# A change to a kernel

A Trainium2 kernel in raw Bass. Each change is traced through the code before it is run; then its result is given, and at the end why.

## The reference

~~~python
import numpy as np
import jax
import jax.numpy as jnp
def _softmax(x, axis=-1):
    return jax.nn.softmax(x, axis=axis)
def _gelu(x):
    return jax.nn.gelu(x, approximate=True)
def _silu(x):
    return jax.nn.silu(x)
def _sigmoid(x):
    return jax.nn.sigmoid(x)
def _layernorm(x, axis=-1, eps=1e-05):
    m = jnp.mean(x, axis=axis, keepdims=True)
    v = jnp.var(x, axis=axis, keepdims=True)
    return (x - m) / jnp.sqrt(v + eps)
def _scatter_add(tgt, idx, src, axis=0):
    return tgt.at[idx].add(src)
def _segment_sum(src, seg, n):
    return jax.ops.segment_sum(src, seg, n)
kernel_name = 'mk_seq_preln_d1_jaxref_r4_96f8ed'
def setup_inputs(seed: int=0):
    np.random.seed(seed)
    _w = jnp.asarray
    def _L0_attn_setup():
        import jax, jax.numpy as jnp
        import numpy as np
        B, T, D = (2, 512, 256)
        H = 16
        HD = D // H
        WINDOW = 128
        N_GLOBAL = 1
        SCALE = 1.0 / np.sqrt(HD)
        def _attend_mask(T):
            idx = jnp.arange(T)
            dist = jnp.abs(idx[:, None] - idx[None, :])
            attend = dist <= WINDOW
            glb = idx < N_GLOBAL
            attend = attend | glb[:, None] | glb[None, :]
            return attend
        key = jax.random.key(seed)
        ks = jax.random.split(key, 5)
        scale_w = 1.0 / np.sqrt(D)
        return {'x': jax.random.normal(ks[0], (B, T, D), dtype=jnp.float32), 'Wq': jax.random.normal(ks[1], (D, D), dtype=jnp.float32) * scale_w, 'Wk': jax.random.normal(ks[2], (D, D), dtype=jnp.float32) * scale_w, 'Wv': jax.random.normal(ks[3], (D, D), dtype=jnp.float32) * scale_w, 'Wo': jax.random.normal(ks[4], (D, D), dtype=jnp.float32) * scale_w}
    _L0_attn_in = _L0_attn_setup()
    def _L0_ffn_setup():
        import jax, jax.numpy as jnp
        import numpy as np
        def _bitlinear(x, w_latent):
            scale = jax.lax.stop_gradient(jnp.clip(jnp.mean(jnp.abs(w_latent), axis=1, keepdims=True), 1e-05, None))
            tern = jnp.clip(jnp.round(w_latent / scale), -1.0, 1.0)
            w = w_latent + jax.lax.stop_gradient(tern - w_latent)
            return x @ (w * scale).T
        key = jax.random.key(seed)
        ks = jax.random.split(key, 6)
        dim, hidden, rank = (256, 1024, 16)
        B, S = (4, 1024)
        x = jax.random.normal(ks[0], (B, S, dim), dtype=jnp.float32)
        w_fc = 0.02 * jax.random.normal(ks[1], (hidden, dim), dtype=jnp.float32)
        w_proj = 0.02 * jax.random.normal(ks[2], (dim, hidden), dtype=jnp.float32)
        u = 0.02 * jax.random.normal(ks[3], (hidden, rank), dtype=jnp.float32)
        v = 0.02 * jax.random.normal(ks[4], (rank, dim), dtype=jnp.float32)
        fast_b = jax.random.normal(ks[5], (rank, rank), dtype=jnp.float32)
        gate = jnp.float32(0.05)
        return {'x': x, 'fast_b': fast_b, 'w_fc': w_fc, 'w_proj': w_proj, 'u': u, 'v': v, 'gate': gate}
    _L0_ffn_in = _L0_ffn_setup()
    _d = {'L0_attn_x': _L0_attn_in['x'], 'L0_attn_Wq': _L0_attn_in['Wq'], 'L0_attn_Wk': _L0_attn_in['Wk'], 'L0_attn_Wv': _L0_attn_in['Wv'], 'L0_attn_Wo': _L0_attn_in['Wo'], 'L0_ffn_fast_b': _L0_ffn_in['fast_b'], 'L0_ffn_w_fc': _L0_ffn_in['w_fc'], 'L0_ffn_w_proj': _L0_ffn_in['w_proj'], 'L0_ffn_u': _L0_ffn_in['u'], 'L0_ffn_v': _L0_ffn_in['v'], 'L0_ffn_gate': _L0_ffn_in['gate']}
    _x0 = _d['L0_attn_x']
    _d['L0_attn_x'] = jax.random.normal(jax.random.fold_in(jax.random.key(seed), 1), (4, 2048, 256), dtype=_x0.dtype)
    del _x0
    return _d
def reference(L0_attn_x, L0_attn_Wq, L0_attn_Wk, L0_attn_Wv, L0_attn_Wo, L0_ffn_fast_b, L0_ffn_w_fc, L0_ffn_w_proj, L0_ffn_u, L0_ffn_v, L0_ffn_gate):
    def _L0_attn_ref(x, Wq, Wk, Wv, Wo):
        import jax, jax.numpy as jnp
        import numpy as np
        B, T, D = (2, 512, 256)
        H = 16
        HD = D // H
        WINDOW = 128
        N_GLOBAL = 1
        SCALE = 1.0 / np.sqrt(HD)
        def _attend_mask(T):
            idx = jnp.arange(T)
            dist = jnp.abs(idx[:, None] - idx[None, :])
            attend = dist <= WINDOW
            glb = idx < N_GLOBAL
            attend = attend | glb[:, None] | glb[None, :]
            return attend
        Bb, Tt, Dd = x.shape
        q = (x @ Wq.T).reshape(Bb, Tt, H, HD).transpose(0, 2, 1, 3)
        k = (x @ Wk.T).reshape(Bb, Tt, H, HD).transpose(0, 2, 1, 3)
        v = (x @ Wv.T).reshape(Bb, Tt, H, HD).transpose(0, 2, 1, 3)
        attend = _attend_mask(Tt)
        logits = jnp.einsum('bhqd,bhkd->bhqk', q, k) * SCALE
        logits = jnp.where(attend[None, None, :, :], logits, -jnp.inf)
        weights = jax.nn.softmax(logits, axis=-1)
        weights = jnp.nan_to_num(weights)
        out = jnp.einsum('bhqk,bhkd->bhqd', weights, v)
        out = out.transpose(0, 2, 1, 3).reshape(Bb, Tt, Dd)
        return out @ Wo.T
    def _L0_ffn_ref(x, fast_b, w_fc, w_proj, u, v, gate):
        import jax, jax.numpy as jnp
        import numpy as np
        def _bitlinear(x, w_latent):
            scale = jax.lax.stop_gradient(jnp.clip(jnp.mean(jnp.abs(w_latent), axis=1, keepdims=True), 1e-05, None))
            tern = jnp.clip(jnp.round(w_latent / scale), -1.0, 1.0)
            w = w_latent + jax.lax.stop_gradient(tern - w_latent)
            return x @ (w * scale).T
        h = _bitlinear(x, w_fc) + gate * (x @ v.T @ fast_b.T @ u.T)
        r = jnp.maximum(h, 0.0)
        return _bitlinear(r * r, w_proj)
    x = L0_attn_x
    x = x + _L0_attn_ref(_layernorm(x, axis=-1), L0_attn_Wq, L0_attn_Wk, L0_attn_Wv, L0_attn_Wo)
    x = x + _L0_ffn_ref(_layernorm(x, axis=-1), L0_ffn_fast_b, L0_ffn_w_fc, L0_ffn_w_proj, L0_ffn_u, L0_ffn_v, L0_ffn_gate)
    return x
_drawn_inputs = setup_inputs
def setup_inputs(seed=0):
    import zlib
    import numpy as np
    out = dict(_drawn_inputs(seed))
    spreads = {}
    factors = {'L0_ffn_fast_b': 8.0, 'L0_ffn_u': 8.0, 'L0_ffn_v': 8.0}
    for name, (base, spread) in spreads.items():
        noise = np.random.default_rng([zlib.crc32(name.encode()), seed]).standard_normal(out[name].shape)
        drawn = base * np.exp(spread * noise) if base else spread * noise
        out[name] = jnp.asarray(drawn.astype(out[name].dtype))
    for name, factor in factors.items():
        out[name] = (out[name] * factor).astype(out[name].dtype)
    return out
~~~

## The kernel

This version passes the check below. Parts that the changes do not touch are left out, as marked.

~~~python
from contextlib import ExitStack
import numpy as np
import concourse.bass as bass
from concourse import mybir
ACT = mybir.ActivationFunctionType
ALU = mybir.AluOpType
AX = mybir.AxisListType
F32 = mybir.dt.float32
F32R = mybir.dt.float32r
BF16 = mybir.dt.bfloat16
P = 128
B, T, D = 4, 2048, 256
H, HD = 16, 16
HID = 1024
RANK = 16
MH = HID // P
N = B * T
KT = D // P
GT = 512
TB = GT // P
G = N // GT
# ... lines 22 to 36 left out
NQ = 4
UPG = H // NQ
# ... lines 39 to 41 left out
Q_BUFS = 6
# ... lines 43 to 54 left out
        self.ring, self.turn = g % 4, g // 4
# ... lines 56 to 69 left out
class Norm:
    def __init__(self, nc, ctx, name, outer=None, powers=0):
        self.powers = powers
        def sb(n, shape):
            return ctx.enter_context(nc.sbuf_tensor(f"{name}_{n}", shape, F32))
# ... lines 75 to 85 left out
        self.s_step, self.s_sd, self.s_back, self.s_shift, self.s_scaled, self.s_power = (
            (outer or ctx).enter_context(nc.semaphore(f"{name}_{n}")) for n in ("step", "sd", "back", "shift", "scaled", "power"))
# ... lines 88 to 186 left out
        ins = pe.matmul(out, lhs_lo[k], rhs_hi[k], start=False, stop=(k == n - 1))
# ... lines 188 to 202 left out
def stage_project(nc, x, attn_w, q_dram, k_dram, va_dram, o_dram, weights, sh):
    NB, QR, VS = T // P, 32, VROW + VW
    with ExitStack() as ctx:
        def sb(name, shape, dt=F32):
            return ctx.enter_context(nc.sbuf_tensor(f"p_{name}", shape, dt))
        def sem(name):
            return ctx.enter_context(nc.semaphore(f"p_{name}"))
# ... lines 210 to 229 left out
        ident = sb("ident", [P, P])
# ... lines 231 to 241 left out
        banks = [ctx.enter_context(nc.psum_tensor(f"p_bank{i}", [P, GT], F32)) for i in range(8)]
        t_bank, qk_bank, v_bank = banks[0:2], banks[2:6], banks[6:8]
        w_bank, x0_bank = (banks[2], banks[4], banks[6]), banks[7]
        c_bank = x0_bank[:, P:2 * P]
        turn_bank, over_bank, sum_bank, total_bank = banks[0], banks[1], banks[2], banks[3]
# ... lines 247 to 253 stand in the diff
        s_chi, s_clo = sem("c_hi"), sem("c_lo")
        s_x = [sem(f"x_in{i}") for i in range(4)]
        s_t, s_hi, s_lo = sem("turned"), sem("xt_hi"), sem("xt_lo")
# ... lines 257 to 278 left out
        def _(sp):
            sp.dma_start(x0[:], x[:, 0:1, :].rearrange("b a d -> (b a) d")).then_inc(s_x0, DMA)
            def load_x(q):
                sp.dma_start(xb[:, q.ring], x_v[bass.ds(q.g, 1)].rearrange("a p t d -> (a p) t d")
                             ).then_inc(s_x[q.ring], DMA)
# ... lines 284 to 290 left out
            def body(at):
# ... lines 292 to 296 left out
                if (q := at(LP)) and q.g == G - 2:
                    sp.wait_ge(s_t, G * KT)
# ... lines 299 to 313 left out
            sp.wait_ge(s_v, G * TB)
            for n in range(1, PRELOADED):
                sh.load_unit(sp, Unit(n), q_dram, k_dram)
            for par in range(2):
                sp.wait_ge(s_qout[par], DMA * STORES * (G // 2))
                sp.wait_ge(s_kout[par], DMA * STORES * (G // 2))
            sp.wait_ge(s_vstored, DMA * G)
# ... lines 321 to 323 left out
        def _(pool):
# ... lines 325 to 328 left out
            pool.memset(va[:, :, 0:VROW].rearrange("p n (h e) -> p n h e", e=VW)[:, :, :, HD:VW], 1.0
                        ).then_inc(s_ones, 1)
# ... lines 331 to 367 left out
                        own_mask()
            sweep(body, LP)
# ... lines 370 to 377 stand in the diff
                pe.wait_ge(s_w[w], DMA)
                for k in range(KT):
                    for m in range(KT):
                        ins = pe.transpose(w_bank[w][:, k * D + m * P:k * D + m * P + P],
                                           w_in[:, w, m, k * P:k * P + P], ident[:])
                ins.then_inc(s_wt, 1)
            def idle_products(bank, count):
                for n in range(count):
                    pe.matmul(bank[:, 0:P], ones[:], ones[:], start=True, stop=True)
# ... lines 387 to 413 left out
            def body(at):
                def turn():
                    if q := at(LT):
                        pe.wait_ge(norm.s_scaled, q.g + 1)
                        for k in range(KT):
                            wait(pe, s_lo, (q.g - 1) * KT + k + 1)
# ... lines 420 to 424 left out
                if q:
                    pe.wait_ge(s_lo, q.g * KT + KT)
# ... lines 427 to 440 left out
                if q:
# ... lines 442 to 446 left out
                    for t in range(TB):
                        wait(pe, s_vout, q.g * TB + t - 1)
                        cut = slice(t * P, (t + 1) * P)
                        three_pass(pe, v_bank[t % 2][:, 0:D + H], [a[:, cut] for a in xh], [a[:, cut] for a in xl],
# ... lines 451 to 455 left out
            for i in range(LP, G + LP):
# ... lines 457 to 479 stand in the diff
            act.activation(x0_sd[:], x0_ve[:], ACT.Sqrt).then_inc(s_x0sd, 1)
            def w_high(w):
                act.wait_ge(s_wt, w + 1)
                for k in range(KT):
                    for m in range(KT):
                        ins = act.activation(head_columns(wt_hi[:, w, k], m), head_rows(w_bank[w][:, k * D:(k + 1) * D], m),
                                             ACT.Copy)
                ins.then_inc(s_whi, 1)
            def body(at):
# ... lines 489 to 499 left out
                def v(b):
                    act.wait_ge(s_v, q.g * TB + b + 1)
                    act.activation(va[:, bass.ds(q.g * TB + b, 1), :].rearrange("p a (h e) -> p (a h) e", e=VW)
                                   [:, :, 0:HD],
                                   v_bank[b % 2][:, 0:D + H].rearrange("p (h e) -> p h e", e=HD),
                                   ACT.Copy).then_inc(s_vout, 1)
# ... lines 506 to 528 left out
                if t and t.g == 0:
                    act.wait_ge(s_wlo, 1)
                    act.activation(wq_t[:].rearrange("p k n -> p (k n)"), w_bank[0][:], ACT.Copy).then_inc(s_whi, 1)
                if t:
                    wait(act, s_v, (t.g - 2) * TB + TB)
                    for k in range(KT):
                        act.wait_ge(s_t, t.g * KT + k + 1)
                        act.activation(xt_hi[:, t.par, k, :], t_bank[k][:], ACT.Copy).then_inc(s_hi, 1)
                if q:
                    mid(0)
                    high(3)
                    if q.g == 0:
                        act.wait_ge(s_ones, 1)
# ... lines 542 to 552 left out
            norm.root_eps(act, Group(1))
            w_high(1)
# ... lines 555 to 565 stand in the diff
            dve.memset(norm.eps[:], EPS)
            dve.wait_ge(s_x0, DMA)
# ... lines 568 to 594 left out
            def body(at):
# ... lines 596 to 620 left out
                if first:
                    dve.wait_ge(s_x[n.ring], (n.turn + 1) * DMA)
# ... lines 623 to 631 left out
                if t:
                    for k in range(KT):
                        dve.wait_ge(s_hi, t.g * KT + k + 1)
                        dve.tensor_tensor(xt_lo[:, t.par, k, :], t_bank[k][:],
                                          xt_hi[:, t.par, k, :].bitcast(F32), ALU.subtract).then_inc(s_lo, 1)
# ... lines 637 to 670 left out
            for i in range(LP, G + LP):
                step(body, i)
            dve.wait_ge(s_vout, G * TB)
            token_maxima(B - 1).then_inc(s_rv, 1)
            dve.wait_ge(s_rpe, 1)
            dve.tensor_reduce(m_neg[:], turn_bank[0:B * H, 0:P], AX.X, ALU.max, negate=True).then_inc(s_rv, 1)
            dve.wait_ge(s_rv, 2)
            dve.tensor_scalar(m_diag[:], ident[0:B * H, 0:B * H], m_neg[:, 0:1], None, ALU.mult).then_inc(s_rv, 1)
            dve.wait_ge(s_rpe, 2)
            for b in range(B):
                ins = dve.tensor_tensor(w0[:, b], s0_of[:, b],
# ... lines 682 to 689 stand in the diff
            dve.wait_ge(s_rv, 5)
            dve.scalar_tensor_tensor(out=picked[:].rearrange("p h e -> p (h e)"), in0=sum_bank[:, 0:VROW],
# ... lines 692 to 694 left out
            dve.tensor_copy(row[:], total_bank[0:B, 0:VROW].rearrange("b (h e) -> b h e", h=H)[:, :, 0:HD]
                            ).then_inc(s_rv, 1)
class Unit:
    def __init__(self, n):
        self.n, self.i = n, n % UPB
        self.gi, self.hq, self.batch = self.i // UPG, n % UPG, n // UPB
        self.g, self.gpar = n // UPG, n // UPG % 2
        self.p0, self.q, self.upar, self.uhalf = n % P0_BUFS, n % Q_BUFS, n % 2, n // 2
# ... lines 703 to 720 left out
L_MAX, L_SHIFT, L_SCORE, L_SUM, L_OUT = 2, 3, 5, 6, 7
# ... lines 722 to 730 left out
class Weights:
    WORDS = 4 * KT * HID // 2 + 2 * KT * D + HID + 2 * KT * P + 2 * D + MH
    def __init__(self, nc, outer, wo, fast_b, w_fc, w_proj, u, v, gate):
        def sem(name):
            return outer.enter_context(nc.semaphore(f"w_{name}"))
        with ExitStack() as place:
            def sb(name, shape, dt=F32R):
                return place.enter_context(nc.sbuf_tensor(f"w_{name}", shape, dt))
            sb("ahead", [P, NQ * KROW // 2 + Q_BUFS * NQ * GT // 2])
            self.w1_t, self.w2_t = sb("w1_t", [P, KT, HID]), sb("w2_t", [P, MH, D])
# ... lines 741 to 746 left out
        self.s_pt, self.s_pc, self.s_lo = sem("turned"), sem("copied"), sem("low")
        self.s_u, self.s_mag, self.s_fill = sem("u"), sem("mag"), sem("fill")
    def begin_early(self, nc, ctx):
# ... lines 750 to 759 stand in the diff
        self.below = sb("below", [P, D])
        self.mag1, self.half1, self.nhalf1 = sb("mag1", [P, MH]), sb("half1", [P, MH]), sb("nhalf1", [P, MH])
        self.mag2, self.half2, self.nhalf2 = sb("mag2", [P, KT]), sb("half2", [P, KT]), sb("nhalf2", [P, KT])
        self.inv1 = sb("inv1", [P, MH])
# ... lines 764 to 771 stand in the diff
            if g == 2:
                sp.dma_start(self.w1_in[:], self.w_fc.rearrange("(m p) k -> p m k", p=P)).then_inc(self.s_w1in, DMA)
# ... lines 774 to 779 left out
                sp.dma_start(self.fb_t[:], self.fast_b.rearrange("a b -> b a")).then_inc(self.s_in, DMA)
            if g == 7:
# ... lines 782 to 788 stand in the diff
        elif i == self.SCALES1:
            self.dve_scales(dve, self.mag1, self.half1, self.nhalf1, D, 4, 0)
            dve.reciprocal(self.inv1[:], self.mag1[:]).then_inc(self.s_dve, 1)
        elif i == self.U:
# ... lines 793 to 798 left out
        elif i == self.U + 1:
# ... lines 800 to 805 left out
        elif i == self.SUMS2 or i == self.SUMS2 + 2:
            self.dve_sums(dve, self.w2_in, self.s_w2in, self.mag2, (i - self.SUMS2) // 2, 1)
        elif i == self.SCALES2:
            self.dve_scales(dve, self.mag2, self.half2, self.nhalf2, HID, KT, self.DONE1)
        elif i == self.SCALES2 + 2:
            dve.wait_ge(self.s_dve, self.DONE2)
# ... lines 812 to 822 stand in the diff
                         self.s_tern2, MH + n)
    def dve_sums(self, dve, w, landed, mag, m, count):
# ... lines 825 to 844 left out
    def dve_low(self, dve):
# ... lines 846 to 850 left out
        dve.tensor_scalar(self.v_low[:], self.ring[1][:, 0:KT * RANK].rearrange("p (k r) -> p k r", k=KT),
                          self.gate_c[:, 0:1], None, ALU.mult).then_inc(self.s_lo, 1)
        dve.wait_ge(self.s_fill, 2)
        dve.wait_ge(self.s_lo, 1)
# ... lines 855 to 857 left out
        dve.tensor_copy(self.v_t[:, :, 1, 32:32 + RANK], self.v_low[:]).then_inc(self.s_lo, 1)
        dve.wait_ge(self.s_lo, 2)
        dve.tensor_tensor(self.v_t[:, :, 0, 32:32 + RANK], self.v_low[:],
                          self.v_t[:, :, 0, 0:RANK].bitcast(F32), ALU.subtract).then_inc(self.s_lo, 1)
        dve.wait_ge(self.s_pc, 1)
        dve.tensor_tensor(self.wo_lo[:].rearrange("p k n -> p (k n)"), self.ring[0][:],
                          self.wo_hi[:].bitcast(F32).rearrange("p k n -> p (k n)"), ALU.subtract).then_inc(self.s_lo, 1)
    def pe_wo(self, pe):
        pe.wait_ge(self.s_in, self.SMALL * DMA)
        for k in range(KT):
            for m in range(KT):
                ins = pe.transpose(self.ring[0][:, k * D + m * P:k * D + m * P + P],
                                   self.wo_in[:, m, k * P:k * P + P], self.ident[:])
        ins.then_inc(self.s_pt, 1)
        for k in range(KT):
            ins = pe.matmul(self.ring[1][:, k * RANK:(k + 1) * RANK], self.v_in[:, k * P:k * P + P], self.fb_t[:],
                            start=True, stop=True)
        ins.then_inc(self.s_pt, 1)
# ... lines 876 to 899 stand in the diff
                                   self.w2_in[:, m, (2 * n + i) * P:(2 * n + i + 1) * P], self.ident[:])
        ins.then_inc(self.s_pt, 1)
    def pe_mag(self, pe):
        pe.wait_ge(self.s_mag, 1)
        pe.wait_ge(self.s_pc, 8)
        for c in range(2):
            for m in range(KT):
                ins = pe.matmul(self.ring[0][:, c * D + m * P:c * D + m * P + P], self.ones[:], self.mag_diag[:, m, :],
                                start=True, stop=True)
        ins.then_inc(self.s_pt, 1)
    def act_wo(self, act):
        act.wait_ge(self.s_pt, 1)
        act.activation(self.wo_hi[:].rearrange("p k n -> p (k n)"), self.ring[0][:], ACT.Copy).then_inc(self.s_pc, 1)
# ... lines 913 to 919 stand in the diff
    def act_w2(self, act, n):
# ... lines 921 to 927 stand in the diff
class Shared:
    def __init__(self, nc, outer, ctx, row, band, weights_words):
        def sb(name, shape, dt=F32):
            return ctx.enter_context(nc.sbuf_tensor(f"e_{name}", shape, dt))
        def sem(name):
            return outer.enter_context(nc.semaphore(f"e_{name}"))
        self.nc, self.row, self.band = nc, row, band
        with ExitStack() as place:
            def over(name, shape, dt=F32):
                return place.enter_context(nc.sbuf_tensor(f"f_{name}", shape, dt))
            fill = NQ * KROW // 2 - 4 * TB * D
            self.o_rows = over("o", [P, 2, TB, D])
            self.ot_hi, self.ot_lo = over("o_t_hi", [P, KT, GT], F32R), over("o_t_lo", [P, KT, GT], F32R)
# ... lines 941 to 962 left out
        self.ident = sb("ident", [P, P])
# ... lines 964 to 972 left out
        self.banks = [psum[:, i, :] for i in range(8)]
        self.score = [psum[:, 0:2, :].rearrange("p a n -> p (a n)"), psum[:, 2, :]]
        self.sum_bank, self.turn = self.banks[4], [self.banks[i] for i in (3, 5, 6, 7)]
# ... lines 976 to 979 left out
        self.s_load, self.s_row0 = [sem(f"qk_in{i}") for i in range(Q_BUFS)], sem("row0_out")
        self.s_band, self.s_zero, self.s_ones = sem("band"), sem("zero"), [sem(f"ones{q}") for q in range(UPG)]
# ... lines 982 to 984 left out
    def keep(self, nc, ctx):
        ctx.enter_context(nc.sbuf_tensor("e_place", [P, self.words], F32))
# ... lines 987 to 1008 left out
    def pool_band(self, pool, tri):
# ... lines 1010 to 1017 left out
        for side, col in ((0, 0), (1, WINDOW - SUB)):
            pool.wait_ge(self.s_band, 2 + side * QUADS)
# ... lines 1020 to 1027 stand in the diff
    def dve_sums_turned(self, dve, u):
        dve.wait_ge(self.s_sum, u.n + 1)
        wait(dve, self.s_den, u.n - 1)
        wait(dve, self.s_num, u.n - 1)
        dve.transpose(self.turned[:, u.upar].rearrange("p b e -> p (b e)"), self.sum_bank).then_inc(self.s_turned, 1)
# ... lines 1033 to 1035 left out
def stage_attend(nc, outer, block, q_dram, k_dram, va_dram, o_dram, sh, weights, feed):
    with ExitStack() as ctx:
        def sb(name, shape, dt=F32):
            return ctx.enter_context(nc.sbuf_tensor(f"a_{name}", shape, dt))
        def sem(name):
            return outer.enter_context(nc.semaphore(f"a_{name}"))
        kt, qw, ident, turned, p0, t0, den, rden, num, ob = (
            sh.kt, sh.qw, sh.ident, sh.turned, sh.p0, sh.t0, sh.den, sh.rden, sh.num, sh.ob)
        vw = sb("v", [P, 2, TB + 2, VROW])
        v0 = sb("v0", [P, 2, UPG * VW])
# ... lines 1046 to 1049 left out
        d0 = sb("d0", [P, 2, TILES])
        rest = sb("max_rest", [P, SUB])
# ... lines 1052 to 1058 stand in the diff
        s_row = [sem("row0"), sem("row1")]
        s_tile, s_m = sem("tile"), sem("m")
# ... lines 1061 to 1064 left out
        s_d0, s_p0 = sem("d0"), sem("p0")
# ... lines 1066 to 1082 left out
        def _(sp):
            def body(at):
                if (u := at(L_SHIFT)) and u.last:
                    if u.n < Q_BUFS:
                        sp.wait_ge(s_zero, u.n + 1)
# ... lines 1088 to 1092 left out
                if (u := at(L_SHIFT)) and u.hq == 0:
                    wait(sp, s_sum, u.n - UPG)
# ... lines 1095 to 1098 left out
                if (u := at(L_SHIFT)) and u.gi == 0 and u.hq == 0:
                    wait(sp, s_t0, (u.batch - 1) * UPB)
                    for j in range(QUADS):
                        sp.dma_start(v0[j * SUB:(j + 1) * SUB, u.batch % 2],
                                     va_dram[bass.ds(u.batch * T, 1), j * UPG * VW:(j + 1) * UPG * VW]
                                     .to_broadcast((SUB, UPG * VW))).then_inc(s_v0[u.batch % 2], DMA)
                if (u := at(0)) and u.n >= PRELOADED:
                    wait(sp, s_score, (u.n - Q_BUFS) * CHUNKS + CHUNKS)
# ... lines 1107 to 1122 left out
        def _(pool):
            identity(pool, ident[:], s_ident)
            pool.memset(gate0[:], 1.0).then_inc(s_gate0, 1)
            pool.wait_ge(s_gate0, 1)
            pool.memset(gate0[:, 0:QUADS], 0.0).then_inc(s_gate0, 1)
            pool.wait_ge(s_gate0, 2)
# ... lines 1129 to 1138 stand in the diff
                first, sign = ((CUT_AHEAD, 1), (CUT_BEHIND, -1))[side]
                blocks = pe_w[:, u.upar].rearrange("p (a c q) -> p a c q", a=2, q=P)[:, half, first::CUT_STEP, :]
# ... lines 1141 to 1143 left out
            def body(at):
                um, us, uo = at(L_SHIFT), at(L_SCORE), at(L_OUT)
                if um and um.last:
                    pool.wait_ge(s_high, um.pair + 1)
                    wait(pool, s_low, um.pair)
                    pool.tensor_tensor(rest[:], mt[:], shift[:, um.ppar, HIGH, :], ALU.subtract).then_inc(s_rest, 1)
# ... lines 1150 to 1155 left out
                if um and um.last:
                    pool.wait_ge(s_mid, um.pair + 1)
                    pool.tensor_tensor(shift[:, um.ppar, LOW, :], rest[:], shift[:, um.ppar, MID, :], ALU.subtract
                                       ).then_inc(s_low, 1)
                if us:
                    pool.wait_ge(s_p0, us.n + 1)
                    if us.gi == 0:
                        pool.tensor_tensor(p0[:, us.p0], p0[:, us.p0], gate0[:], ALU.mult).then_inc(s_gate, 1)
                        pool.wait_ge(s_gate, us.batch * UPG + us.hq + 1)
# ... lines 1165 to 1169 left out
                if um:
                    pool.wait_ge(s_tile_read, um.n * TILES + TILES)
                    wait(pool, s_p0, um.n - 1)
                    pool.tensor_tensor(d0[:, um.upar].rearrange("p (t j) -> p t j", j=QUADS), key0_scores(um),
                                       mx[:, um.ppar, um.upar * TILES:(um.upar + 1) * TILES].rearrange("p (t j) -> p t j", j=QUADS), ALU.subtract
                                       ).then_inc(s_d0, 1)
# ... lines 1176 to 1186 left out
                if us:
                    if us.n == UNITS - 1:
# ... lines 1189 to 1194 stand in the diff
            def body(at):
                ux, us, up = at(L_MAX), at(L_SCORE), at(L_SUM)
                def max_tile(j):
                    if not ux:
                        return
                    if j == 0:
                        pe.wait_ge(s_load[ux.q], sh.loaded(ux))
                    wait(pe, s_tile_read, ux.n * TILES + j + 1 - TURN_BANKS)
                    start, lo, hi = keys_of(ux.gi, j)
                    for h in range(NQ):
                        ins = pe.matmul(sh.tile_bank(j)[h * SUB:(h + 1) * SUB, lo:hi],
                                        qw[ux.q][0:SLOT_ROWS, h, j * SUB:(j + 1) * SUB],
                                        kt[ux.hq][0:SLOT_ROWS, h, start + lo:start + hi], start=True, stop=True)
                    ins.then_inc(s_tile, 1)
                def score_bank(n):
# ... lines 1210 to 1212 left out
                    if n == 0:
                        if us.n == 0:
                            pe.wait_ge(s_init, 3)
                        if us.n < UPG:
                            pe.wait_ge(s_ones[us.hq], 1)
# ... lines 1218 to 1233 left out
                def sum_block(o):
# ... lines 1235 to 1242 left out
                    if in_group(up.gi, kb):
                        third, col, _, qb, m = [x for x in SCORE_TILES if x[2] == kb][0]
                        for j in range(NQ):
                            c0 = j * HEAD_COLS + third * GT + col * P
                            h = j * UPG + up.hq
                            ins = pe.matmul(sum_bank[32 * j:32 * j + VW, qb * P:(qb + m) * P],
# ... lines 1249 to 1252 left out
                            ins.then_inc(s_sum, 1)
                for _, n in BEFORE_TILES:
# ... lines 1255 to 1269 stand in the diff
                        else:
                            sum_block(n)
# ... lines 1272 to 1282 left out
        def _(act):
            act.wait_ge(s_ident, 2)
# ... lines 1285 to 1296 stand in the diff
                    feed.act_o_high(act, Group(1))
                if um and um.last:
                    act.wait_ge(s_m, um.pair + 1)
                    wait(act, s_row[um.ppar], um.phalf * DMA * SHIFT_ROWS)
                    act.activation(shift[:, um.ppar, HIGH, :], mt[:], ACT.Copy).then_inc(s_high, 1)
                for c in range(CHUNKS):
# ... lines 1303 to 1308 left out
                    if um and um.last and c == 2:
                        act.wait_ge(s_rest, um.pair + 1)
                        act.activation(shift[:, um.ppar, MID, :], rest[:], ACT.Copy).then_inc(s_mid, 1)
                    if um and c == CHUNKS - 1:
                        act.wait_ge(s_d0, um.n + 1)
                        wait(act, s_den, um.n + 1 - P0_BUFS)
                        act.activation(p0[:, um.p0], d0[:, um.upar, :], ACT.Exp).then_inc(s_p0, 1)
# ... lines 1316 to 1323 stand in the diff
            march(body, L_OUT)
        @block.vector
        def _(dve):
            dve.wait_ge(sh.s_band, BAND_DONE)
            def body(at):
                ux, um, us, uo = at(L_MAX), at(L_SHIFT), at(L_SCORE), at(L_OUT)
                if um and um.last:
                    dve.wait_ge(s_tile_read, um.n * TILES + TILES)
                    wait(dve, s_rest, um.pair)
                    dve.transpose(mt[:], mx[:, um.ppar, :]).then_inc(s_m, 1)
                if uo and uo.n < UNITS - 2:
                    sh.dve_sums_turned(dve, uo)
                    if not ux:
                        sh.dve_denominators(dve, uo)
                for j in range(TILES):
                    if ux:
                        start, lo, hi = keys_of(ux.gi, j)
                        bank, place = sh.tile_bank(j), masked_place(ux, j)
                        if j == 0:
                            wait(dve, s_d0, ux.n - 1)
                        if j == TILES - QUADS:
                            wait(dve, s_d0, ux.n)
                        dve.wait_ge(s_tile, ux.n * TILES + j + 1)
                        dve.tensor_tensor_reduce(
                            out=masked[:, place + lo:place + hi], in0=bank[:, lo:hi],
                            in1=band[:, lo:hi], scale=1.0, scalar=NEG, op0=ALU.add, op1=ALU.max,
                            accum_out=mx[:, ux.ppar, ux.upar * TILES + j:ux.upar * TILES + j + 1]).then_inc(s_tile_read, 1)
# ... lines 1351 to 1368 left out
class Feed:
    def __init__(self, nc, ctx, x, o_dram, sh, weights, out):
        def sem(name):
            return ctx.enter_context(nc.semaphore(f"f_{name}"))
        self.sh, self.w = sh, weights
        self.scaled = ctx.enter_context(nc.sbuf_tensor("f_scaled", [P, 2, 2 * D], F32))
        self.norm = Norm(nc, ctx, "n2", powers=1)
        banks = sh.banks
# ... lines 1377 to 1383 left out
        self.s_xt, self.s_hi, self.s_lo = sem("xn_turned"), sem("xt_hi"), sem("xt_lo")
# ... lines 1385 to 1395 left out
        sh = self.sh
# ... lines 1397 to 1408 left out
    def load_x(self, sp, q):
        if q.g == 0:
            sp.wait_ge(self.sh.s_score, (UNITS - 2) * CHUNKS)
        wait(sp, self.s_out[q.ring], q.turn * DMA)
        sp.dma_start(self.sh.x_rows[:, q.ring], self.x_v[q.g]).then_inc(self.s_xin[q.ring], DMA)
    def store_attention(self, sp):
        sh = self.sh
# ... lines 1416 to 1419 left out
    def store_last(self, sp, q):
        for c in range(2):
            sp.wait_ge(self.s_fin, q.g * KT + c + 1)
            sp.dma_start(self.out_v[q.g][:, 2 * c:2 * c + 2], self.sh.x_rows[:, q.ring, 2 * c:2 * c + 2]
                         ).then_inc(self.s_out[q.ring], DMA)
    def store(self, sp, q):
        sp.wait_ge(self.s_fin, q.g * KT + KT)
        sp.dma_start(self.out_v[q.g], self.sh.x_rows[:, q.ring]).then_inc(self.s_out[q.ring], DMA)
    def pe_turn_o(self, pe, q, z=None):
# ... lines 1429 to 1433 left out
        for k in range(KT):
            wait(pe, self.s_lo, (q.g - 2) * KT + k + 1)
# ... lines 1436 to 1441 left out
    def pe_turn_norm(self, pe, q):
        pe.wait_ge(self.norm.s_scaled, q.g + 1)
        for k in range(KT):
            if q.g < G - 1:
                pe.wait_ge(self.s_otc, (q.g + 1) * KT + k + 1)
            else:
                pe.wait_ge(self.s_lo, (q.g - 1) * KT + k + 1)
# ... lines 1449 to 1453 left out
        w, sh = self.w, self.sh
# ... lines 1455 to 1465 left out
    def pe_low_rank(self, pe, q):
        w, sh = self.w, self.sh
        pe.wait_ge(self.s_lo, q.g * KT + KT)
# ... lines 1469 to 1484 left out
        sh = self.sh
# ... lines 1486 to 1501 left out
    def act_o_high(self, act, q):
        for k in range(KT):
            act.wait_ge(self.s_ot, q.g * KT + k + 1)
            wait(act, self.s_a, (q.g - 1) * 2 + 2)
            act.activation(self.sh.ot_hi[:, k, :], self.t_bank[k][:], ACT.Copy).then_inc(self.s_oth, 1)
    def act_norm_high(self, act, q):
        for k in range(KT):
            act.wait_ge(self.s_xt, q.g * KT + k + 1)
            wait(act, self.s_h, (q.g - 2) * MH + MH)
            act.activation(self.sh.xt_hi[:, q.par, k, :], self.t_bank[k][:], ACT.Copy).then_inc(self.s_hi, 1)
    def act_z_high(self, act, q):
        act.wait_ge(self.s_z, q.g + 1)
        wait(act, self.s_h, q.g * MH)
        act.activation(self.sh.zs[:], self.t_bank[0][:], ACT.Copy).then_inc(self.s_zhi, 1)
    def act_squares(self, act, q, j):
        sh = self.sh
# ... lines 1518 to 1525 left out
        sh = self.sh
# ... lines 1527 to 1538 left out
    def dve_x1(self, dve, q):
        dve.wait_ge(self.s_xin[q.ring], (q.turn + 1) * DMA)
# ... lines 1541 to 1550 left out
    def dve_norm_low(self, dve, q):
        for k in range(KT):
            dve.wait_ge(self.s_hi, q.g * KT + k + 1)
            dve.tensor_tensor(self.sh.xt_lo[:, q.par, k, :], self.t_bank[k][:],
                              self.sh.xt_hi[:, q.par, k, :].bitcast(F32), ALU.subtract).then_inc(self.s_lo, 1)
# ... lines 1556 to 1561 left out
        sh = self.sh
# ... lines 1563 to 1585 left out
def stage_feed(block, feed):
    sh, norm = feed.sh, feed.norm
# ... lines 1588 to 1592 left out
    def _(sp):
# ... lines 1594 to 1609 left out
        for i in range(4):
            sp.wait_ge(feed.s_out[i], DMA * (G // 4 + (i == (G - 1) % 4)))
# ... lines 1612 to 1694 left out
def layer(nc, x, wq, wk, wv, wo, fast_b, w_fc, w_proj, u, v, gate, out):
# ... lines 1696 to 1699 left out
    with ExitStack() as outer:
        row = outer.enter_context(nc.sbuf_tensor("row", [B, H, HD], F32))
        band = outer.enter_context(nc.sbuf_tensor("band", [P, -(-WINDOW // 16) * 16], BF16))
        with ExitStack() as place:
            weights = Weights(nc, outer, wo, fast_b, w_fc, w_proj, u, v, gate)
# ... lines 1705 to 1728 left out
~~~

## The check

Each version is built for the chip and then run in the instruction-level simulator with its race detector on. The run must end, and the outputs must be finite and agree with the reference within bounds. A version can fail by a data race, a semaphore race, a deadlock, NaN or inf, wrong values, a read of memory that it has not written, or a refusal by the build. The simulator fills memory that was never written with NaN and refuses most reads of bytes that still belong to an earlier tile. The race detector takes semaphore waits and drains, with what follows from them, as order. Queue order serves between TensorE's matmuls and transposes, except in the row-tile case below; on another engine it does not order a compute instruction's write after an earlier compute instruction's read, whatever the distance. It also counts as data races, when nothing orders them, two engines on one PSUM bank and 32-partition quadrant, reads included; two matmuls from different row tiles of one tiling mode into one bank and quadrant; and two Pool instructions in which different Q7 cores both read or both write the same 16 partitions, the cores being counted from each operand's start partition. A wait on an engine's compute instruction covers its earlier compute instructions. Most reads of SBUF or PSUM bytes last written under another tensor's name are refused, padding included.

## Change 1, to the kernel above

~~~diff
--- before.py
+++ after.py
@@ -247,7 +247,8 @@
         norm = Norm(nc, ctx, "n1")
         ones = sb("ones", [P, P])
         tri = sb("tri", [P, 2, P], BF16)
-        weights.begin(nc, ctx, ident, ones, (qk_bank[2], qk_bank[3], v_bank[0], v_bank[1]))
+        weights.begin(nc, ctx, ident, ones, (qk_bank[2], qk_bank[3], v_bank[0], v_bank[1]),
+                      (total_bank, v_bank[0], v_bank[1], sum_bank))
         s_w, s_id, s_ones, s_tile1 = [sem(f"weights_in{w}") for w in range(3)], sem("ident"), sem("ones"), sem("ones_tile")
         s_wt, s_whi, s_wlo, s_wv = sem("w_turned"), sem("w_hi"), sem("w_lo"), sem("wv_copies")
         s_x0, s_x0v, s_x0sd, s_x0pe = sem("x0_in"), sem("x0_vector"), sem("x0_sd"), sem("x0_tensor")
@@ -370,8 +371,8 @@
             sh.pool_band(pool, tri)
             pool.wait_ge(sh.s_band, BAND_DONE)
             pool.wait_ge(s_v, G * TB)
-            sh.pool_zeros(pool)
-            pool.wait_ge(sh.s_zero, Q_BUFS)
+            sh.pool_zeros(pool, (0, 1))
+            pool.wait_ge(sh.s_zero, 2)
         @block.tensor
         def _(pe):
             def turn_w(w):
@@ -457,23 +458,33 @@
                 step(body, i)
             pe.wait_ge(s_rest, G * 2 * KT)
             weights.pe_wo(pe)
+            weights.pe_w1(pe, 0)
             pe.wait_ge(s_vout, G * TB)
-            weights.pe_w1(pe, 0)
+            weights.pe_w1(pe, 1)
             pe.wait_ge(s_rv, 1)
             pe.transpose(turn_bank[0:B * H, 0:P], m_tok[:], ident[:]).then_inc(s_rpe, 1)
-            weights.pe_w1(pe, 1)
+            weights.pe_w1(pe, 2)
+            weights.pe_w1(pe, 3)
             pe.wait_ge(s_rv, 3)
             pe.matmul(over_bank[:, 0:B * H], ones[0:B * H, :], m_diag[:], start=True, stop=True).then_inc(s_rpe, 1)
-            idle_products(total_bank, 10)
+            for n in range(2):
+                weights.pe_u(pe, n)
+            idle_products(turn_bank, 10)
             pe.wait_ge(s_rexp, 1)
+            pe.wait_ge(weights.s_pc, 5)
             for n in range(NB):
                 for b in range(B):
                     ins = pe.matmul(sum_bank[QR * b:QR * b + H, 0:VROW], w0[:, b, n, :], v_of[:, b, n, 0:VROW],
                                     start=(n == 0), stop=(n == NB - 1))
             ins.then_inc(s_rpe, 1)
+            for n in range(2):
+                weights.pe_w2(pe, n)
             pe.wait_ge(s_rv, 7)
             pe.matmul(total_bank[0:B, 0:VROW], seq_of[:], picked[:].rearrange("p h e -> p (h e)"),
                       start=True, stop=True).then_inc(s_rpe, 1)
+            for n in range(2, 4):
+                weights.pe_w2(pe, n)
+            weights.pe_mag(pe)
         @block.scalar
         def _(act):
             act.wait_ge(s_x0v, 3)
@@ -555,11 +566,16 @@
             for i in range(LP, G + LP):
                 step(body, i)
             weights.act_wo(act)
-            weights.act_w1(act, 0)
-            weights.act_w1(act, 1)
+            for n in range(4):
+                weights.act_w1(act, n)
             act.wait_ge(s_rv, 4)
             act.activation(w0[:].rearrange("p b n h -> p (b n h)"), w0[:].rearrange("p b n h -> p (b n h)"), ACT.Exp
                            ).then_inc(s_rexp, 1)
+            for n in range(2):
+                weights.act_u(act, n)
+            for n in range(4):
+                weights.act_w2(act, n)
+            weights.act_mag(act)
         @block.vector
         def _(dve):
             dve.memset(ones[:], 1.0).then_inc(s_tile1, 1)
@@ -682,8 +698,6 @@
                                         over_bank[:, b * H:(b + 1) * H].unsqueeze(1).broadcast_to([P, NB, H]), ALU.add)
             ins.then_inc(s_rv, 1)
             weights.dve_low(dve)
-            for n in range((2 * G - weights.TERN2) // 2, 4 * KT):
-                weights.dve_ternary2(dve, n)
             dve.wait_ge(s_rpe, 3)
             dve.wait_ge(s_mask, MASKS)
             dve.reciprocal(rden[:], sum_bank[:, HD:VW]).then_inc(s_rv, 1)
@@ -750,10 +764,10 @@
         self.u_in = ctx.enter_context(nc.sbuf_tensor("z_u_in", [P, MH, RANK], F32))
         self.u_div = ctx.enter_context(nc.sbuf_tensor("z_u_div", [P, MH, RANK], F32))
         self.u_hi = ctx.enter_context(nc.sbuf_tensor("z_u_hi", [P, MH, RANK], F32R))
-    def begin(self, nc, ctx, ident, ones, ring):
+    def begin(self, nc, ctx, ident, ones, ring, w1_ring):
         def sb(name, shape, dt=F32):
             return ctx.enter_context(nc.sbuf_tensor(f"z_{name}", shape, dt))
-        self.nc, self.ident, self.ones, self.ring = nc, ident, ones, ring
+        self.nc, self.ident, self.ones, self.ring, self.w1_ring = nc, ident, ones, ring, w1_ring
         self.w1_in, self.w2_in, self.wo_in = sb("w1_in", [P, MH, D]), sb("w2_in", [P, KT, HID]), sb("wo_in", [P, KT, D])
         self.v_in, self.fb_t = sb("v_in", [RANK, D]), sb("fb_t", [RANK, RANK])
         self.gate_c = sb("gate", [P, 1])
@@ -764,8 +778,6 @@
         self.u_rows = sb("u_rows", [P, MH, 4, P // 4])
         self.mag_diag = sb("mag_diag", [P, KT, P])
         self.v_low = sb("v_low", [P, KT, RANK])
-    def move(self, ident, ring):
-        self.ident, self.ring = ident, ring
     SMALL = 5
     def load(self, sp, g):
         with self.nc.allow_non_contiguous_dma(reason="16 by 16, turned"):
@@ -782,7 +794,8 @@
                 sp.dma_start(self.w2_in[:], self.w_proj.rearrange("(m p) k -> p m k", p=P)).then_inc(self.s_w2in, DMA)
     def pool_fill(self, pool):
         pool.memset(self.u_rows[:], 0.0).then_inc(self.s_fill, 1)
-    SUMS1, SCALES1, U, TERN1, SUMS2, SCALES2, TERN2 = 2, 6, 7, 10, 13, 17, 26
+    SUMS1, SCALES1, U, SUMS2, SCALES2 = 2, 6, 7, 13, 17
+    TERN1, TERN2 = (9, 10, 11, 12, 14, 16, 18, 20), range(21, 21 + 4 * KT)
     def dve_part(self, dve, i):
         if self.SUMS1 <= i < self.SUMS1 + 4:
             self.dve_sums(dve, self.w1_in, self.s_w1in, self.mag1, 2 * (i - self.SUMS1), 2)
@@ -812,11 +825,11 @@
             for m in range(KT):
                 ins = dve.tensor_scalar(self.mag_diag[:, m, :], self.ident[:], self.mag2[:, m:m + 1], None, ALU.mult)
             ins.then_inc(self.s_mag, 1)
-        elif self.TERN1 <= i < self.TERN1 + 2 * MH and i % 2 == 0:
-            m = (i - self.TERN1) // 2
+        elif i in self.TERN1:
+            m = self.TERN1.index(i)
             self.dve_ternary(dve, self.w1_in[:, m, :], self.half1[:, m:m + 1], self.nhalf1[:, m:m + 1], self.s_tern1, m)
-        elif i >= self.TERN2 and i % 2 == 0:
-            self.dve_ternary2(dve, (i - self.TERN2) // 2)
+        elif i in self.TERN2:
+            self.dve_ternary2(dve, self.TERN2.index(i))
     def dve_ternary2(self, dve, n):
         c, m = divmod(n, KT)
         self.dve_ternary(dve, self.w2_in[:, m, c * D:(c + 1) * D], self.half2[:, m:m + 1], self.nhalf2[:, m:m + 1],
@@ -876,24 +889,23 @@
     def pe_w1(self, pe, n):
         k, c = divmod(n, 2)
         pe.wait_ge(self.s_tern1, MH)
-        if n == 2:
-            pe.wait_ge(self.s_lo, 4)
-        if n == 3:
-            pe.wait_ge(self.s_lo, 1)
         for m in range(TB):
-            ins = pe.transpose(self.ring[(2 + n) % 4][:, m * P:m * P + P],
+            ins = pe.transpose(self.w1_ring[n][:, m * P:m * P + P],
                                self.w1_in[:, c * TB + m, k * P:k * P + P], self.ident[:])
         ins.then_inc(self.s_pt, 1)
     def pe_u(self, pe, n):
         pe.wait_ge(self.s_u, 3)
-        pe.wait_ge(self.s_pc, 2 + n)
+        pe.wait_ge(self.s_pc, 3 + n)
         for m in range(TB):
             ins = pe.transpose(self.ring[2 + n][:, m * P:m * P + P],
                                self.u_rows[:, n * TB + m].rearrange("p s r -> p (s r)"), self.ident[:])
         ins.then_inc(self.s_pt, 1)
     def pe_w2(self, pe, n):
         pe.wait_ge(self.s_tern2, KT * (n + 1))
-        pe.wait_ge(self.s_pc, 4 + n)
+        if n == 0:
+            pe.wait_ge(self.s_lo, 4)
+        if n >= 2:
+            pe.wait_ge(self.s_pc, 4 + n)
         for i in range(2):
             for m in range(KT):
                 ins = pe.transpose(self.ring[n][:, i * D + m * P:i * D + m * P + P],
@@ -913,7 +925,7 @@
     def act_w1(self, act, n):
         k, c = n // 2, n % 2 * GT
         act.wait_ge(self.s_pt, 3 + n)
-        act.activation(self.w1_t[:, k, c:c + GT], self.ring[(2 + n) % 4][:], ACT.Copy).then_inc(self.s_pc, 1)
+        act.activation(self.w1_t[:, k, c:c + GT], self.w1_ring[n][:], ACT.Copy).then_inc(self.s_pc, 1)
     def act_u(self, act, n):
         act.wait_ge(self.s_pt, 7 + n)
         act.activation(self.u_t[:, n * GT:(n + 1) * GT], self.ring[2 + n][:], ACT.Copy).then_inc(self.s_pc, 1)
@@ -921,7 +933,6 @@
         act.wait_ge(self.s_pt, 9 + n)
         act.activation(self.w2_t[:, 2 * n:2 * n + 2, :].rearrange("p a b -> p (a b)"), self.ring[n][:], ACT.Copy
                        ).then_inc(self.s_pc, 1)
-    COPIES = 12
     def act_mag(self, act):
         act.wait_ge(self.s_pt, 13)
         act.activation(self.mag_row[:], self.ring[0][:], ACT.Copy).then_inc(self.s_pc, 1)
@@ -1020,8 +1031,8 @@
             for j in range(QUADS):
                 rows = slice(j * SUB, (j + 1) * SUB)
                 pool.tensor_copy(band[rows, col:col + SUB], tri[rows, side, rows]).then_inc(self.s_band, 1)
-    def pool_zeros(self, pool):
-        for i in range(Q_BUFS):
+    def pool_zeros(self, pool, slots):
+        for i in slots:
             pool.memset(self.qw[i][SLOT_ROWS:P], 0.0).then_inc(self.s_zero, 1)
     def ones_filled(self, eng, q):
         eng.memset(self.kt[q][SLOT_ROWS:P].bitcast(F32), MINUS_ONES).then_inc(self.s_ones[q], 1)
@@ -1052,7 +1063,6 @@
         shift = sb("shift", [P, 2, SHIFT_ROWS, SUB], BF16)
         pe_w = sb("weights", [P, 2, NQ * HEAD_COLS])
         score, sum_bank = sh.score, sh.sum_bank
-        weights.move(ident, sh.banks[0:3] + [sum_bank])
         s_init, s_ident, s_gate0 = sem("init"), sem("ident"), sem("gate0")
         s_zero, s_ones, s_load = sh.s_zero, sh.s_ones, sh.s_load
         s_v, s_v0 = [sem("v_in0"), sem("v_in1")], [sem("v0_in0"), sem("v0_in1")]
@@ -1129,10 +1139,8 @@
             for j in range(QUADS):
                 pool.memset(gate0[j * SUB:j * SUB + 1, QUADS:QUADS + 1], 0.0).then_inc(s_gate0, 1)
             pool.wait_ge(s_gate0, 2 + QUADS)
-            for q in range(1, UPG):
-                sh.ones_filled(pool, q)
-            for q in range(1, UPG):
-                pool.wait_ge(s_ones[q], 1)
+            sh.pool_zeros(pool, (2, 3))
+            sh.ones_filled(pool, 1)
             def cut(u, half, side):
                 if side == 0:
                     pool.wait_ge(s_exp, u.n * CHUNKS + (half + 1) * CHUNKS // 2)
@@ -1189,6 +1197,11 @@
                         feed.norm.power(pool, Group(0))
                     cut(us, 1, 0)
                     cut(us, 1, 1)
+                if um and um.n == 0:
+                    sh.ones_filled(pool, 2)
+                if um and um.n == 1:
+                    sh.ones_filled(pool, 3)
+                    sh.pool_zeros(pool, range(4, Q_BUFS))
             march(body, L_OUT)
         @block.tensor
         def _(pe):
@@ -1255,15 +1268,6 @@
                     score_bank(n)
                 for j in range(TILES):
                     max_tile(j)
-                    if ux and ux.n == 0 and j in (1, 3):
-                        pe.wait_ge(s_ident, 2)
-                        weights.pe_w1(pe, 2 + j // 2)
-                    if ux and ux.n == 0 and j in (5, 7):
-                        weights.pe_u(pe, j // 2 - 2)
-                    if ux and ux.n == 0 and j in (9, 11, 13, 15):
-                        weights.pe_w2(pe, j // 2 - 4)
-                    if ux and ux.n == 1 and j == 3:
-                        weights.pe_mag(pe)
                     for kind, n in AFTER_TILE[j]:
                         if kind == "score":
                             score_bank(n)
@@ -1285,12 +1289,6 @@
             act.activation(kt[0][SLOT_ROWS:P].bitcast(F32).rearrange("p h t -> p (h t)"),
                            ident[SLOT_ROWS:P, 0:1].broadcast_to([P - SLOT_ROWS, NQ * KROW // 2]), ACT.Copy,
                            bias=MINUS_ONES, scale=0.0).then_inc(s_ones[0], 1)
-            for n in (2, 3):
-                weights.act_w1(act, n)
-            for n in range(2):
-                weights.act_u(act, n)
-            for n in range(4):
-                weights.act_w2(act, n)
             def body(at):
                 us, um, uo = at(L_SCORE), at(L_SHIFT), at(L_OUT)
                 if uo and uo.n == UNITS - 2:
@@ -1316,8 +1314,6 @@
                 if uo and uo.n == UNITS - 2:
                     feed.act_norm_high(act, Group(0))
                 if um and um.n == 0:
-                    weights.act_mag(act)
-                    act.wait_ge(weights.s_pc, weights.COPIES)
                     for bank in (score[0], score[1], sum_bank):
                         act.activation(bank[:], ident[:, 0:1].broadcast_to(list(bank.shape)), ACT.Copy, scale=0.0
                                        ).then_inc(s_init, 1)
~~~

### Trace

1. Hunks, in order.
- `weights.begin` gains `w1_ring` = banks 3, 6, 7, 2. `ring` stays banks 4, 5, 6, 7.
- Pool in project zeroes `qw` slots 0 and 1 only, to `s_zero` 2.
- PE in project: `pe_w1` 2..3, `pe_u` 0..1, `pe_w2` 0..3 and `pe_mag` all move here. `idle_products` goes from bank 3 to bank 0, and a wait on `s_pc` 5 precedes the `sum_bank` matmuls.
- ACT in project: the matching copies, around the `Exp`.
- DVE: the tail loop of `dve_ternary2` goes. `TERN1` becomes a tuple, `TERN2` a range 21..28.
- `begin` takes the new argument; `move` goes.
- `pe_w1`, `pe_u`, `pe_w2` and `act_w1` get new waits and banks; `COPIES` goes.
- `pool_zeros` takes slots. In attend, slots 2, 3 and `kt[1]` are filled first, `kt[2]`, `kt[3]` and slots 4, 5 inside the march.
- Attend's PE and ACT weight work and the `s_pc` wait before `s_init` go.

2. Do the ternary steps still all run? The old tail started at `(2 * G - 26) // 2` = 3, so `dve_part` runs up to i = 31. `TERN1` holds 8 values, equal to MH. `TERN2` is 21..28, 8 values, equal to 4 * KT. Earlier branches take 2..5, 6, 7, 8, 13, 15, 17 and 19; `TERN1` takes 9, 10, 11, 12, 14, 16, 18, 20. Nothing is shadowed. `s_tern1` reaches 8 and `s_tern2` reaches 8, as `KT * (3 + 1)` needs.

3. Do the `s_pt` counts match? `pe_wo` gives 1, 2; `pe_w1` gives 3..6; `pe_u` gives 7, 8; `pe_w2` gives 9..12; `pe_mag` gives 13. ACT waits 1, then `3 + n`, `7 + n`, `9 + n`, 13. The issue order on PE agrees.

4. Do the `s_pc` counts protect the banks? `act_wo` makes 1, `act_w1` makes 2..5 (banks 3, 6, 7, 2), `act_u` makes 6, 7, `act_w2` makes 8..11 and `act_mag` makes 12.
- `pe_u(0)` into bank 6 waits 3, the copy of `w1_ring[1]`.
- `pe_u(1)` into bank 7 waits 4, the copy of `w1_ring[2]`.
- `pe_w2(0)` into bank 4 waits `s_lo` 4, and DVE's fourth low step itself follows `s_pc` 1. Bank 5 is read for `s_lo` 1, so `pe_w2(1)` is covered too.
- `pe_w2(2)` waits 6 and `pe_w2(3)` waits 7, the `act_u` copies.
- `pe_mag` waits 8, the copy from bank 4.
Each reuse has its reader finished.

5. Can PE, ACT and DVE block each other? ACT finishes four `act_w1`, then waits `s_rv` 4. PE gets past `s_rv` 1 and 3 on DVE's own steps, and of ACT `pe_u` needs only `s_pc` 4. DVE's `s_rv` 4 needs `s_rpe` 2, issued before `pe_u`. `Exp` follows, then PE's sums give `s_rpe` 3. `dve_low` needs `s_pt` and `s_pc` from `pe_wo` and `act_wo`, both earlier. No cycle.

6. `pe_w1(0)` writes bank 3 before `s_vout`. Bank 3 is `qk_bank[1]`; `pe.wait_ge(s_rest, G * 2 * KT)` precedes it, four per group, one for each q/k bank. The increments of `s_rest` are not printed. Bank 2 comes later still.

7. `idle_products(turn_bank, 10)` overwrites bank 0. DVE read it for `m_neg`, an `s_rv` step that precedes the wait on `s_rv` 3 already taken by PE. Bank 1 is DVE's at that time, a different bank.

8. Attend's fills: SP waits `s_zero` `u.n + 1` for u.n < 6 at an odd, last unit: 2, 4, 6. Two come from project, two from the Pool prologue, two at um.n = 1. The last are needed when u.n = 5 reaches `L_SHIFT`. `s_ones[2]` is needed at us.n = 2 (step 7); the fill is at um.n = 0 (step 3). `s_ones[3]` is filled at step 4 and used at step 8. The maxima read only rows `0:SLOT_ROWS`, so late fills do not meet them.

9. Now the contents of bank 2. `pe_w1(pe, 3)` has k = 1, c = 1 and writes `self.w1_ring[3][:, m * P:m * P + P]` for m 0..3, so all 128 partitions and all 512 columns of `sum_bank` hold transposed `w1_in`. After `s_tern1` 8 those weights are ternary, since `pe_w1` waits for the ternaries and reads `w1_in` itself.

10. The row sums follow: `sum_bank[QR * b:QR * b + H, 0:VROW]`, QR = 32 and H = 16. They write partitions 0..15, 32..47, 64..79, 96..111. Does the rest get written again? The Trainium skill's PSUM page says `first_mm` clears bits, not data, and that bytes a matmul does not write keep their old data. So partitions 16..31, 48..63, 80..95 and 112..127 keep ternary weights.

11. Does anything read them? `dve.reciprocal(rden[:], sum_bank[:, HD:VW])` reads all partitions at column 16. Stale partition p holds `w1_in[16, 4, 128 + p]`, quantised. The reference rounds w / mean|w|, so it is 0 where |w| < mean / 2, about 0.4 sigma, near 31% of entries. Of 64 stale partitions about 20 hold exactly 0. Their reciprocal is inf.

12. Did the older contents avoid this? Bank 2 then held finite q/k projection values, practically never exactly 0, so `rden` was finite there and the mask removed it.

13. Does the mask save the new values? `scalar_tensor_tensor` with `in0=sum_bank[:, 0:VROW]` writes `picked[:]`; its remaining operands are not printed. If it multiplies by `rden` and a mask, inf times an element 0 or a mask 0 is NaN. `pe.matmul(total_bank[0:B, 0:VROW], seq_of[:], picked[:]...)` contracts over partitions; a zero of `seq_of` times inf or NaN is NaN. Thus `row` becomes NaN. Even without that product, `rden` itself has inf on the way.

14. Could a race come first? `s_pc` 5 covers ACT's read of bank 2 before the sums, and `s_rpe` 3 is counted at the sums before DVE reads. The destinations `w2_t`, `u_t` and `mag_row`, now written in project, may share bytes with its buffers; the placement lines are left out.

15. The one certain finding is the zero denominators in the sixteen unwritten rows of each quadrant of `sum_bank`, on every schedule. Orders and counts elsewhere close. The forecast is inf from `reciprocal`, then NaN in the token-0 rows of the output; an overlap of the moved weight destinations is a lesser possibility.

Verdict before the run: it produces NaN or inf (chance of passing: 8 in 100).

### Result

The version produced NaN or inf.

~~~text
NonfiniteError: p_rden has 23 nonfinite elements, 17.96875%
~~~

## Trying a fix

Steps 9 to 11 found this fault. `p_rden` is their `rden`, 17.96875% is 23 of its 128 elements, close to the estimated 20. A repair must make column 16 nonzero after the copy `s_pc` 5 counts; the idle products can do it.

~~~diff
--- before.py
+++ after.py
@@ -470,7 +470,7 @@
             for n in range(2):
                 weights.pe_u(pe, n)
-            idle_products(turn_bank, 10)
+            pe.wait_ge(weights.s_pc, 5)
+            idle_products(sum_bank, 10)
             pe.wait_ge(s_rexp, 1)
-            pe.wait_ge(weights.s_pc, 5)
             for n in range(NB):
                 for b in range(B):
~~~

Ones times ones over 128 rows puts 128 into columns 0 to 127 of every partition, so the unwritten rows have finite reciprocals. ACT makes the fifth `s_pc` before waiting on `s_rv` 4, so the earlier wait closes no cycle. Space is unchanged. The risk is what the stop hid: the moved destinations, and Pool's late fills, which start at `SLOT_ROWS` and have no wait between them and operands from partition 0. Chance of passing: 62 in 100.

The patched version failed with a data race.

~~~text
RaceCondition: Serialization hazard (Pool instruction with Q7 core 0 writing SBUF partitions 96-111 then Pool instruction with Q7 core 6 writing SBUF partitions 96-111): the earlier instruction is Pool instruction #159 and engine Pool is only synchronized with Pool instructions through #156 when the current instruction issues; two Q7 cores both reading, or both writing, the same 16 SBUF partitions at the same time can corrupt data and hang the Pool engine (seen on trn2 hardware). Make the Pool engine wait for the earlier instruction's completion before it issues the current one.
Earlier instruction:
I-4168 :  PL Memset out=[dt.float32@e_k_set+1188864:[[12384, 32], [1, 4128]]] mode=Const constant=3212885888  update:S[e_ones1]++1
Current instruction:
[cut]
~~~

### A second try, on top of the first

The `p_rden` fault is gone; a second one that it hid shows. Pool #159, the float32 memset that raises `e_ones1`, is `sh.ones_filled(pool, 1)`. Its 32 partitions start at 96, so core 0 writes 96-111. The later Pool instruction, cut from the message, likely starts at partition 0, where core 6 has those partitions. Pool is synchronized only through #156. Change 1 removed the loop of `pool.wait_ge(s_ones[q], 1)` and put further fills inside the march, with no wait on either side. A repair can order every fill against the Pool work around it: `s_ones[1]` in the prologue, `s_d0` before both march fills, `s_ones[2]` and `s_zero` at `Q_BUFS` after them. That keeps the late fills where the change put them.

~~~diff
--- before.py
+++ after.py
@@ -1142,4 +1142,5 @@
             sh.pool_zeros(pool, (2, 3))
             sh.ones_filled(pool, 1)
+            pool.wait_ge(s_ones[1], 1)
             def cut(u, half, side):
                 if side == 0:
@@ -1199,8 +1200,12 @@
                     cut(us, 1, 1)
                 if um and um.n == 0:
+                    pool.wait_ge(s_d0, 1)
                     sh.ones_filled(pool, 2)
+                    pool.wait_ge(s_ones[2], 1)
                 if um and um.n == 1:
+                    pool.wait_ge(s_d0, 2)
                     sh.ones_filled(pool, 3)
                     sh.pool_zeros(pool, range(4, Q_BUFS))
+                    pool.wait_ge(s_zero, Q_BUFS)
             march(body, L_OUT)
         @block.tensor
~~~

A wait covers the engine's earlier instructions, so each fill now has completed Pool work before it and is complete before the next. Every new wait is on an increment that Pool has already issued, so none can close a cycle. `s_zero` totals 2 + 2 + 2 = 6. A Pool instruction in the left-out lines between the `s_d0` step and the fills would escape the wait, and the moved weight destinations could still overlap something. Chance of passing: 80 in 100.

The patched version passed the check.

The passing run, with no chip run, confirms finite denominators and the Pool order. The patch cures both faults; which added wait was needed was not tested alone. It gives up overlap: the idle products now follow `s_pc` 5, and Pool waits around its late fills. `rden` depends on that filler staying. "A repair must make column 16 nonzero" is too strong: another bank for `pe_w1(pe, 3)` could serve. That the cut instruction's written operand starts at partition 0 is more than likely: core 6 has partitions 96-111 only when the cores are counted from 0. Which instruction it is remains unshown. "Is complete before the next" holds between a group of fills and the Pool work after it. Inside a group no wait stands between the fills, and none is needed there, since all start at `SLOT_ROWS`, each core keeps its own partitions, and each fill writes its own slot of `qw` or `kt`.

## Why change 1 failed

The rule that decides the first fault is on the Trainium skill's PSUM page: `first_mm` clears bits, not data, and unwritten bytes keep their old contents. Before the change, bank 2 last held q/k projection values, practically never 0.

The second fault falls under the check's rule for Pool: two instructions in which different Q7 cores both read or both write the same 16 partitions need a wait or an explicit drain between them, the cores being counted from each operand's start. The removed waits on `s_ones` gave that order after the fills.

A chip would hold the same zeros, since bytes that a matmul does not write keep their old data; what its reciprocal makes of them was not run. Spread into `row` through `picked` and the full-partition `total_bank` matmul is likely, but not run, and the operands that would show it are left out.

The trace in hindsight. The forecast of inf was right, and steps 9 to 11 decided it. One claim is too wide: step 15 says that orders and counts elsewhere close. Steps 8 and 14 did not look at Q7 cores counted from each operand's start. The first run stopped at `rden`; once that was mended, the race in attend was reported.

Step 6 rested on the unprinted increments of `s_rest`, and step 13 on the unprinted operands of `scalar_tensor_tensor`. The NaN in `row` foreseen in steps 13 and 15 was never shown by a run. The overlap doubt of step 14 is answered for the simulator by the patched version, which keeps the moved weight copies in project and passed.

To carry over. When a PSUM bank gets a new earlier user, compare the partitions that the later matmuls write with those that the reader covers, and check whether the new leftovers can be exactly 0 under a reciprocal. When a Pool instruction moves or loses a wait, compare the start partitions of its operands, reads with reads and writes with writes, with those of every Pool instruction that no wait separates from it.
